# A change to a kernel

A Trainium2 kernel in Tile. Each change is traced through the code before it is run; then its result is given, and at the end why.

## The inputs

From the reference program:

~~~python
kernel_name = 'mk_gnn_resnorm_d1_gnn_128_55a191'
def setup_inputs(seed: int = 0):
    np.random.seed(seed)
    _w = jnp.asarray
    def _rec_inputs():
        import jax
        import jax.numpy as jnp
        _gk = jax.random.key(seed)
        x = -1.785e-05 + 0.08841 * jax.random.normal(jax.random.fold_in(_gk, 1), (50000, 128), jnp.float32)
        _s = jax.random.randint(jax.random.fold_in(_gk, 2), (400000,), 0, 50000, jnp.int32)
        _d = jax.random.randint(jax.random.fold_in(_gk, 3), (400000,), 0, 50000, jnp.int32)
        _loop = jnp.arange(50000, dtype=jnp.int32)
        src = jnp.concatenate([_s, _d, _loop])
        dst = jnp.concatenate([_d, _s, _loop])
        _o = jnp.argsort(dst, stable=True)
        src = src[_o]
        dst = dst[_o]
        edge_type_16 = jax.random.randint(jax.random.fold_in(_gk, 12), (850000,), 0, 16, jnp.int32)
        return x, src, dst, edge_type_16
    x, src, dst, edge_type_16 = _rec_inputs()
    def _L0_gnn_setup():
        import jax, jax.numpy as jnp
        import numpy as np
        N_ENT = 50000
        N_REL = 16
        N_BASES = 8
        H_DIM = 128
        N_EDGES = 800000
        def _rgcn_layer(h, src, dst, rel, basis, w_comp, loop_w, bias):
            W = jnp.einsum('rb,bio->rio', w_comp, basis)
            seg = dst.astype(jnp.int32) * N_REL + rel.astype(jnp.int32)
            agg = jax.ops.segment_sum(h[src], seg, num_segments=N_ENT * N_REL)
            agg = agg.reshape(N_ENT, N_REL, -1)
            msg = jnp.einsum('nri,rio->no', agg, W)
            out = msg + h @ loop_w + bias
            return jax.nn.relu(out)
        key = jax.random.key(seed)
        ks = jax.random.split(key, 12)
        s = 1.0 / np.sqrt(H_DIM)
        inp = {'entity_emb': jax.random.normal(ks[0], (N_ENT, H_DIM), jnp.float32) * s, 'basis1': jax.random.normal(ks[1], (N_BASES, H_DIM, H_DIM), jnp.float32) * s, 'w_comp1': jax.random.normal(ks[2], (N_REL, N_BASES), jnp.float32) * (1.0 / np.sqrt(N_BASES)), 'loop_w1': jax.random.normal(ks[3], (H_DIM, H_DIM), jnp.float32) * s, 'bias1': jnp.zeros((H_DIM,), jnp.float32), 'basis2': jax.random.normal(ks[4], (N_BASES, H_DIM, H_DIM), jnp.float32) * s, 'w_comp2': jax.random.normal(ks[5], (N_REL, N_BASES), jnp.float32) * (1.0 / np.sqrt(N_BASES)), 'loop_w2': jax.random.normal(ks[6], (H_DIM, H_DIM), jnp.float32) * s, 'bias2': jnp.zeros((H_DIM,), jnp.float32), 'src': jax.random.randint(ks[7], (N_EDGES,), 0, N_ENT, jnp.int32), 'dst': jax.random.randint(ks[8], (N_EDGES,), 0, N_ENT, jnp.int32), 'rel_type': jax.random.randint(ks[9], (N_EDGES,), 0, N_REL, jnp.int32)}
        return inp
    _L0_gnn_all = _L0_gnn_setup()
    _L0_gnn_in = {k: v for k, v in _L0_gnn_all.items() if k in ('basis1', 'w_comp1', 'loop_w1', 'bias1', 'basis2', 'w_comp2', 'loop_w2', 'bias2', )}
    del _L0_gnn_all
    return {
        "x": x,
        "src": src,
        "dst": dst,
        "edge_type_16": edge_type_16,
        "L0_gnn_basis1": _L0_gnn_in["basis1"],
        "L0_gnn_w_comp1": _L0_gnn_in["w_comp1"],
        "L0_gnn_loop_w1": _L0_gnn_in["loop_w1"],
        "L0_gnn_bias1": _L0_gnn_in["bias1"],
        "L0_gnn_basis2": _L0_gnn_in["basis2"],
        "L0_gnn_w_comp2": _L0_gnn_in["w_comp2"],
        "L0_gnn_loop_w2": _L0_gnn_in["loop_w2"],
        "L0_gnn_bias2": _L0_gnn_in["bias2"],
    }
~~~

## The kernel

This version passes the check below. Parts that the changes do not touch are left out, as marked.

~~~python
from contextlib import ExitStack
import concourse.bass as bass
import concourse.tile as tile
from concourse import mybir
from concourse._compat import with_exitstack
from concourse.bass import ds
F32 = mybir.dt.float32
I32 = mybir.dt.int32
BF16 = mybir.dt.bfloat16
U8 = mybir.dt.uint8
U16 = mybir.dt.uint16
AF = mybir.ActivationFunctionType
OP = mybir.AluOpType
AX = mybir.AxisListType
PSUM = bass.MemoryType.PSUM
DRAM = bass.MemoryType.DRAM
P = 128
EPR = 850000
ROW = 10
WN = 12
K = P // WN
S = K * WN
RUN = 672
HALF = K // 2
LIVE = HALF * P
BITS = 6
LK = 64
LBITS = 10
FETCH = 2
WIDE = 20
AT = 8
PER = 5
Q = AT // 2
BANK = 512
WEIGHTS = AT * PER * 8
BITS_AT_ONCE = BANK - WEIGHTS
RING = 6
SPANS = (9, 9)
LEAD = 8
THEN = 3
COPIED = 8
HELD = 3
SEMS = 8
LOADED = 32
J = 4
A = 4
NEAR = 128
BATCH = 4
LAG = BATCH + 2
AHEAD = 3
FIRST = 16
EPS = 1e-5
def divisor(n, most):
    return max(d for d in range(1, most + 1) if n % d == 0)
@with_exitstack
def tile_rgcn_resnorm(
    ctx: ExitStack,
    tc: tile.TileContext,
    x: bass.AP,
    edges: bass.AP,
    row_last: bass.AP,
    basis1: bass.AP,
# ... lines 63 to 70 left out
):
    nc = tc.nc
    N, D = x.shape
    NR, NB = w_comp1.shape
    E = edges.shape[1] // 3
    R, M = -(-E // RUN), E - N
    C = -(-M // (K * P))
    NG = -(-R // P)
    GN, NGR = J * P, -(-N // (J * P))
    T = P // NR // 2
    ROWS = list(range(0, 2 * C, P)) if 2 * C <= P else [0, FIRST, *range(P - 8, 2 * C, P)]
    NP = NG * P * LIVE
    def needed(j):
        end = min(2 * C, ROWS[j + 1] if j + 1 < len(ROWS) else 2 * C) * LIVE
        return min(NG - 1, -(-(end + LIVE) * E // (M * RUN * P)) - 1) if j else 0
    assert D == P and N >= P and edges.shape[0] == 1 and AT * NR == P and PER * NB * WN <= BANK and 2 * K * NB + NB * NR + NR + 1 <= WEIGHTS and WN <= NR and T * J <= 2 * K and PER == HALF and S <= P and C >= 4 and M > 0 and N % C == 0 and N % (A * J) == 0 and GN % (A * J) == 0 and T == A and J * D == BANK and C % BATCH == 1 and C > 4 * BATCH and RUN - LK // 2 == LIVE and 2 * C <= NG * P and N <= 1 << 16 and E % ROW == 0
    full, rest = divmod(N, P)
    U = divisor(full, 15)
    assert E < 1 << 24 and 2 * N < 1 << 24
    dram = ctx.enter_context(tc.tile_pool(name="dram", bufs=1, space=DRAM))
    H1 = dram.tile([N, D], F32, name="H1")
    FULL = dram.tile([2 * NP, 2], F32, name="FULL")
    NL = -(-(N + LK) // GN) * GN
    LREL = dram.tile([2 * NL, 1], F32, name="LREL")
    consts = ctx.enter_context(tc.tile_pool(name="consts", bufs=1))
    ps_c = ctx.enter_context(tc.tile_pool(name="ps_c", bufs=1, space=PSUM))
    col = consts.tile([P, P], F32, name="col")
    nc.gpsimd.iota(col, pattern=[[1, P]], base=0, channel_multiplier=0, allow_small_or_imprecise_dtypes=True)
    part = consts.tile([P, 1], F32, name="part")
    nc.gpsimd.iota(part, pattern=[[0, 1]], base=0, channel_multiplier=1, allow_small_or_imprecise_dtypes=True)
    ident = consts.tile([P, P], F32, name="ident")
    nc.vector.tensor_scalar(ident, col, part, None, op0=OP.is_equal)
    fixed = ps_c.tile([P, BANK], F32, name="fixed")
    table = fixed[:, 2 * K * NB : 2 * K * NB + NB * NR].rearrange("p (b r) -> p b r", b=NB)
    of_rel = fixed[:, WEIGHTS - NR - 1 : WEIGHTS]
    nc.vector.tensor_copy(of_rel, col[:, : NR + 1])
    grid = of_rel[:, :WN]
    small = consts.tile([P, 2], F32, name="eps")
    eps, warm = small[:, 0:1], small[:, 1:2]
    nc.vector.memset(eps, EPS)
    nc.scalar.copy(warm, eps)
    COMP, BASIS, LOOP, BIAS = [], [], [], []
    def weighed():
        for n, (basis, w_comp, loop_w, bias) in enumerate(
            ((basis1, w_comp1, loop_w1, bias1), (basis2, w_comp2, loop_w2, bias2))
        ):
            bs = consts.tile([P, NB, D], F32, name=f"basis{n}")
            nc.scalar.dma_start(bs, basis.rearrange("b i o -> i b o"))
            BASIS.append(bs)
            wc = consts.tile([P, NR, NB], F32, name=f"comp{n}")
            nc.scalar.dma_start(
                wc, bass.AP(tensor=w_comp.tensor, offset=w_comp.offset, ap=[[0, P], [NB, NR], [1, NB]])
            )
            COMP.append(wc)
            lw = consts.tile([P, D], F32, name=f"loop{n}")
            nc.scalar.dma_start(lw, loop_w)
            LOOP.append(lw)
            b = consts.tile([P, D], F32, name=f"bias{n}")
            nc.scalar.dma_start(b, bass.AP(tensor=bias.tensor, offset=bias.offset, ap=[[0, P], [1, D]]))
            BIAS.append(b)
    ps_a = ctx.enter_context(tc.tile_pool(name="ps_a", bufs=3, space=PSUM))
    ps_o = ctx.enter_context(tc.tile_pool(name="ps_o", bufs=2, space=PSUM))
    ps_n = ctx.enter_context(tc.tile_pool(name="ps_n", bufs=2, space=PSUM))
    def gather(to, of, idx):
        return nc.gpsimd.indirect_dma_start(
            out=to, out_offset=None, in_=of, in_offset=bass.IndirectOffsetOnAxis(ap=idx, axis=0)
        )
    def turned(h, m, sb):
        tp = ps_o.tile([P, BANK], F32, name="po")
        nc.tensor.transpose(tp[:, :m], h, ident[:m, :m])
        hT = sb.tile([P, P], F32, name="hT")
        nc.scalar.copy(hT[:, :m], tp[:, :m])
        return hT[:, :m]
    def column(j, first, ap):
        return bass.AP(tensor=edges.tensor, offset=edges.offset + j * E + first, ap=ap)
    rows = [consts.tile([P, D], F32, name=f"g{i}") for i in range(RING * PER)]
    came_of = [tc.alloc_semaphore(f"row{i}") for i in range(RING * PER)]
    filled_times = [0] * (RING * PER)
    src = consts.tile([P, 2 * C * HALF], U16, name="src")
    APART = ((nc.sync, mybir.EngineType.SP), (nc.scalar, mybir.EngineType.Activation))
    apart = [
        [consts.tile([P, D], F32, name=f"g{RING * PER + HELD * i + j}") for j in range(HELD)] for i in range(len(APART))
    ]
    came = [[tc.alloc_semaphore(f"came{i}_{j}") for j in range(SEMS)] for i in range(len(APART))]
    uses = [0] * len(APART)
    earliest = (max(SPANS) + LEAD + 1) // 2 + 1
    far = consts.tile([P, len(ROWS), P], I32, name="far")
    def takers():
        of, first = {}, max(SPANS) + LEAD + 6
        for i, span in enumerate(SPANS):
            for q in range(first + span * i // len(SPANS), 2 * C - LEAD, span):
                while q in of:
                    q += 1
                of[q] = i
        return of
    taken_by = takers()
    key = consts.tile([P, 2 * C * HALF], U8, name="key")
    rel = consts.tile([P, 2 * C * HALF], U8, name="rel")
    node4 = consts.tile([P, C], F32, name="node4")
    which = consts.tile([P, C, J], U8, name="which")
    col4 = consts.tile([P, 2 * P], F32, name="col4")
    nc.gpsimd.iota(col4, pattern=[[J, 2 * P]], base=0, channel_multiplier=0, allow_small_or_imprecise_dtypes=True)
    first_of = consts.tile([1, C], F32, name="first_of")
    apart_by = consts.tile([P, 1], F32, name="apart_by")
    bad = consts.tile([1, 1], I32, name="bad")
    squares = consts.tile([P, NG], F32, name="squares")
    odd = consts.tile([P, 1], F32, name="odd")
    picked = consts.tile([P, 5 * NG + len(ROWS) + 2], F32, name="picked")
    ones = consts.tile([P, 1], F32, name="ones")
    place = consts.tile([P, RUN], F32, name="place")
    bit = fixed[:, WEIGHTS:].bitcast(I32)
    spread = [consts.tile([HALF, S], F32, name=f"spread{h}") for h in range(2)]
    twos = consts.tile([2 * T, T], F32, name="twos")
    within = consts.tile([P, 1], F32, name="within")
    odd_i = consts.tile([P, 1], I32, name="odd_i")
# ... lines 186 to 193 left out
    def set_up(pool):
        for h in range(2):
            nc.gpsimd.iota(
                spread[h],
                pattern=[[1, S]],
                base=-h * HALF * WN,
                channel_multiplier=-WN,
                allow_small_or_imprecise_dtypes=True,
            )
            ahead = pool.tile([HALF, S], F32, name="ahead")
            nc.vector.tensor_scalar(ahead, spread[h], 0.0, None, op0=OP.is_ge)
            nc.vector.scalar_tensor_tensor(spread[h], spread[h], float(WN), ahead, op0=OP.is_lt, op1=OP.mult)
        nc.gpsimd.iota(twos, pattern=[[2, T]], base=0, channel_multiplier=-1, allow_small_or_imprecise_dtypes=True)
        fits = pool.tile([2 * T, T], F32, name="fits")
        nc.vector.tensor_scalar(fits, twos, 0.0, None, op0=OP.is_le)
        nc.vector.scalar_tensor_tensor(twos, twos, -1.0, fits, op0=OP.is_ge, op1=OP.mult)
        later = pool.tile([HALF, 1], F32, name="later")
        nc.vector.tensor_scalar(later, part[:HALF], float(HALF), None, op0=OP.add)
        po = ps_o.tile([P, BANK], F32, name="po")
        nc.tensor.matmul(po[:S, :1], spread[0], part[:HALF], start=True, stop=False)
        nc.tensor.matmul(po[:S, :1], spread[1], later, start=False, stop=True)
        nc.vector.scalar_tensor_tensor(within[:S], po[:S, :1], float(-WN), part[:S], op0=OP.mult, op1=OP.add)
        yield
        none = pool.tile([P, NL // P], F32, name="none")
        nc.vector.memset(none, 0.0)
        for h in range(2):
            nc.sync.dma_start(LREL[h * NL : (h + 1) * NL].rearrange("(p k) o -> p (k o)", p=P), none)
        yield
    def read(j, to, first, step, length, by=nc.sync):
        whole = max(0, min(P, (E - length - first) // step + 1))
        at = j * E + first
        if whole:
            by.dma_start(
                to[:whole], bass.AP(tensor=edges.tensor, offset=edges.offset + at, ap=[[step, whole], [1, length]])
            )
        for row in range(whole, P):
            left = min(E - first - row * step, length)
            if left > 0:
                by.dma_start(
                    to[row : row + 1, :left],
                    bass.AP(tensor=edges.tensor, offset=edges.offset + at + row * step, ap=[[left, 1], [1, left]]),
                )
    def closed_up(word, low, last, bits, wanted=None, within=None):
        for b in range(bits):
            step = 1 << b
            end = last - step
            if wanted is not None:
                end = min(end, wanted + (1 << bits) - (2 << b))
            mask, most = (bit, BITS_AT_ONCE) if within is None else (within, RUN)
            for a in range(0, end, most):
                k = min(most, end - a)
                nc.vector.tensor_scalar(
                    mask[:, :k], word[:, a + step : a + step + k], 1 << low + b, None, op0=OP.bitwise_and
# ... lines 247 to 249 left out
    def runs(g, pool, asked):
        r0 = g * P
        m = min(P, R - r0)
        word = pool.tile([P, RUN], I32, name="word")
        d_i = pool.tile([P, RUN + 1], I32, name="d_i")
        r_i = pool.tile([P, RUN], I32, name="r_i")
# ... lines 256 to 263 left out
        s_i = pool.tile([P, RUN], I32, name="s_i")
# ... lines 265 to 271 left out
        first = pool.tile([P, 1], F32, name="run_first")
        nc.vector.tensor_copy(first, d_i[:, 0:1])
        k_f = pool.tile([P, RUN], F32, name="k_f")
        nc.vector.tensor_scalar(k_f, d_i[:, :RUN], first, None, op0=OP.subtract)
        filled = nc.scalar.copy(quarters[:, :, 3], r_i)
        loop = pool.tile([P, RUN], F32, name="loop_f")
        nc.vector.tensor_tensor(loop, d_i[:, 1:], d_i[:, :RUN], op=OP.subtract)
        nc.vector.scalar_tensor_tensor(quarters[:, :, 2], loop, 0.0, k_f, op0=OP.is_equal, op1=OP.mult)
        loops = pool.tile([P, 1], F32, name="loops")
        nc.vector.tensor_tensor(loops, d_i[:, RUN:], d_i[:, 0:1], op=OP.subtract)
        taken = pool.tile([P, 1], F32, name="taken")
        if ends:
            nc.vector.tensor_scalar(taken, part, float(m - 1), float(RUN), op0=OP.is_lt, op1=OP.mult)
            some = pool.tile([P, 1], F32, name="some")
            nc.vector.tensor_scalar(
                some, part, float(m - 1), float(min(RUN, E - (r0 + m - 1) * RUN)), op0=OP.is_equal, op1=OP.mult
            )
            nc.vector.tensor_add(taken, taken, some)
# ... lines 290 to 292 left out
        to = pool.tile([P, 1], F32, name="to")
        nc.vector.scalar_tensor_tensor(to, part, float(RUN), first, op0=OP.mult, op1=OP.subtract)
        nc.vector.tensor_scalar(to, to, float(r0 * RUN), 0.0, op0=OP.add, op1=OP.max)
        to_i = pool.tile([P, 1], I32, name="to_i")
        nc.vector.scalar_tensor_tensor(to_i, to, float(NP - LIVE), apart_by, op0=OP.min, op1=OP.add)
        full = pool.tile([P, LIVE, 2], F32, name="full")
        nc.vector.memset(full, 0.0)
        if g:
            yield
        for h in range(2):
            nc.sync.dma_start(
                FULL[h * NP + r0 * LIVE : h * NP + (r0 + P) * LIVE].rearrange("(p e) w -> p e w", e=LIVE), full
            )
        yield filled
        yield from closed_up(
            word, 16, RUN, BITS, within=None if g else pool.tile([P, RUN], I32, name="l_word")
        )
        real = pool.tile([P, LIVE], F32, name="real")
        nc.vector.tensor_scalar(real, place[:, :LIVE], taken, None, op0=OP.is_lt)
        nc.vector.tensor_tensor(full[:, :, 0], halves[:, :LIVE, 0], real, op=OP.mult)
        both = pool.tile([P, LIVE], F32, name="both")
        nc.vector.scalar_tensor_tensor(
            both, quarters[:, :LIVE, 3], float(1 << 16), quarters[:, :LIVE, 2], op0=OP.mult, op1=OP.add
        )
        nc.vector.scalar_tensor_tensor(full[:, :, 1], both, first, real, op0=OP.add, op1=OP.mult)
        yield
        nc.gpsimd.indirect_dma_start(
# ... lines 320 to 337 left out
        nc.vector.tensor_scalar(
            picked[:, 5 * g + 1 : 5 * g + 2], taken, float(LIVE), None, op0=OP.is_le
        )
        nc.vector.tensor_scalar(
            picked[:, 5 * g + 2 : 5 * g + 3], loops, float((1 << BITS) - 1), None, op0=OP.is_le
        )
        before = [ROWS[j + 1] for j in range(len(ROWS) - 1) if needed(j) < g]
        nc.vector.tensor_scalar(
            picked[0:1, 5 * g + 3 : 5 * g + 4],
            d_i[0:1, 0:1],
            float(r0 * RUN - max(before, default=0) * LIVE),
            None,
            op0=OP.is_le,
        )
        yield
    def loops_of(g, pool, m, d_i, k_f, r_i, loop, loops, asked):
        word = pool.tile([P, RUN], I32, name="l_word")
# ... lines 355 to 361 left out
        rel = pool.tile([P, LK], F32, name="l_rel")
# ... lines 363 to 365 left out
        to = pool.tile([P, 1], I32, name="l_to")
# ... lines 367 to 376 left out
    def rows_of(j, pool):
        r0 = ROWS[j]
        m = (ROWS[j + 1] if j + 1 < len(ROWS) else 2 * C) - r0
        parts = [pool.tile([P, LIVE, 2], F32, name=name) for name in ("full", "parts")]
# ... lines 381 to 388 left out
        srcf = pool.tile([P, LIVE], F32, name="both")
        nc.vector.tensor_tensor(srcf[:m], parts[0][:m, :, 0], parts[1][:m, :, 0], op=OP.add)
        node = pool.tile([P, RUN], I32, name="word")[:, :LIVE]
# ... lines 392 to 394 left out
        def put(of, to):
            at = to[:, r0 * HALF : (r0 + m) * HALF].rearrange("e (r k) -> e k r", k=HALF)
            for k0 in range(0, HALF, BANK // P):
                n = min(BANK // P, HALF - k0)
                tp = ps_a.tile([P, BANK], F32, name="pa")
# ... lines 400 to 413 left out
        begin = pool.tile([P, HALF], F32, name="begin")
        tiles = halves[:m, :, 0].rearrange("p (k e) -> p k e", e=P)
        nc.vector.tensor_copy(begin[:m], tiles[:, :, 0])
        keyf = pool.tile([P, RUN], I32, name="l_word").bitcast(F32)[:, :LIVE]
# ... lines 418 to 423 left out
        if (r0 + m) * LIVE > M:
            last = pool.tile([P, 1], F32, name="last")
# ... lines 426 to 428 left out
            beyond = pool.tile([P, LIVE], F32, name="real")
# ... lines 430 to 433 left out
        relf = pool.tile([P, LIVE], F32, name="relf")
# ... lines 435 to 439 left out
        po = ps_o.tile([P, BANK], F32, name="po")
        nc.tensor.transpose(po[:HALF, :m], begin[:m], ident[:m, :m])
        offs = pool.tile([HALF, P], F32, name="offs")
# ... lines 443 to 447 left out
        po = ps_o.tile([P, BANK], F32, name="po")
        for h in range(2):
            nc.tensor.matmul(po[:S, :cs], spread[h], half[:, :, h], start=h == 0, stop=h == 1)
        at_i = pool.tile([P, P // 2], I32, name="at_i")
        nc.vector.tensor_scalar(at_i[:S, :cs], po[:S, :cs], within[:S], None, op0=OP.add)
        j_i = pool.tile([P, P // 2], I32, name="j_i")
# ... lines 454 to 473 left out
    def count_up(pool):
        last = 5 * NG + len(ROWS)
        off = pool.tile([1, C], F32, name="off_all")
        even = pool.tile([1, C], F32, name="even")
# ... lines 478 to 495 left out
        pick = pool.tile([P, 2], F32, name="pick")
        nc.vector.tensor_reduce(pick[:, 0:1], squares, AX.X, OP.add)
        nc.vector.tensor_reduce(pick[:, 1:2], picked, AX.X, OP.add)
        total = ps_o.tile([P, BANK], F32, name="po")
        nc.tensor.matmul(total[:1, :2], ones[:, 0:1], pick, start=True, stop=True)
        off = pool.tile([1, 2], F32, name="off2")
# ... lines 502 to 506 left out
    def normed(t, k, m, to, sb):
        st = sb.tile([P, k, 6], F32, name="st")
        mv = sb.tile([P, k, 2], F32, name="mv")
# ... lines 510 to 512 left out
        sd = sb.tile([P, k], F32, name="sd")
        nc.scalar.activation(sd[:m], mv[:m, :, 1], AF.Sqrt, bias=eps[:m])
        yield
        rs = sb.tile([P, k], F32, name="rs")
        nc.vector.reciprocal(rs[:m], sd[:m])
        nm = sb.tile([P, k], F32, name="nm")
# ... lines 519 to 522 left out
    def chunked():
        with (
            tc.tile_pool(name="pr", bufs=1) as pr,
            tc.tile_pool(name="hp", bufs=2) as hp,
            tc.tile_pool(name="sb", bufs=3) as sb,
        ):
            def ks(c):
                return min(K, -(-M // P) - c * K)
            ALONE, halves_of = C - BATCH - 1, [None]
            def nodes(g):
                return min(GN, N - g * GN) // J
            def first(g):
                return max(0, -(-(g * GN - NEAR) // (N // C)) - 1)
            def final(g):
                return min(C - 1, ((g + 1) * GN - 1 + NEAR) // (N // C))
            def of_group(of, g):
                return of[g * GN : g * GN + nodes(g) * J, :].rearrange("(p j) d -> p j d", j=J)
            def summed_over(kinds, k):
                terms = hp.tile([P, K, NB, NR], F32, name="terms", bufs=1)[:, :k]
                nc.vector.tensor_tensor(
                    terms,
                    kinds[:, :, None, :].to_broadcast([P, k, NB, NR]),
                    table[:, None, :, :].to_broadcast([P, k, NB, NR]),
                    op=OP.mult,
                )
                return terms
            def told_apart(of, by, width, c, name):
                k = sum(ks(i) for i in range(c, min(c + Q, C)))
                apart = hp.tile([P, Q * K, width], U8, name=name, bufs=1)[:, :k]
                nc.vector.tensor_tensor(
                    apart,
                    of[:, None, :width].to_broadcast([P, k, width]),
                    by[:, c * K : c * K + k, None].to_broadcast([P, k, width]),
                    op=OP.is_equal,
                )
                return apart
            def weights(c):
                if c % Q == 0:
                    kinds_of[0] = told_apart(of_rel, rel, NR, c, "kinds")
                pm = fixed[:, : 2 * K * NB].rearrange("p (k b) -> p k b", b=NB)
                for i in range(c, min(c + 2, C)):
                    at, to = i % Q * K, pm[:, (i - c) * K : (i - c + 1) * K]
                    terms = summed_over(kinds_of[0][:, at : at + ks(i)], ks(i))
                    yield
                    nc.vector.tensor_reduce(to[:, : ks(i)], terms, AX.X, OP.add)
                    weighed_for[i] = to
                    yield
            def ask_loops(g, n):
                end, few = min(N, (g + T) * GN), min(T, NGR - g)
                if n == 0:
                    while stored[0] < min(NG, -(-(end + NEAR) * E // (N * RUN * P))):
                        next(coming)
                    loaded[0] = end
                asked[0] = hp.tile([2 * T, GN], F32, name="lrel", bufs=1)
                nc.sync.dma_start(
                    asked[0][: 2 * few],
                    bass.AP(
                        tensor=LREL.tensor,
                        offset=LREL.offset + g * GN,
                        ap=[[GN, few], [NL, 2], [1, GN]],
                    ),
                )
            def loop_weights(g, n):
                few = min(T, NGR - g)
                of_nodes = asked[0]
                yield
                which_rel = ps_o.tile([P, BANK], F32, name="po")[:, : few * J]
# ... lines 590 to 597 left out
                both = hp.tile([P, T * J, NR], U8, name="both_kinds", bufs=1)
                nc.vector.tensor_tensor(
                    both[:, : few * J],
                    col[:, None, 1 : NR + 1].to_broadcast([P, few * J, NR]),
                    which_rel[:, :, None].to_broadcast([P, few * J, NR]),
                    op=OP.is_equal,
                )
                yield
                lw = hp.tile([P, T * J, NB], F32, name="lw")
                for k in range(0, few * J, K):
                    m = min(K, few * J - k)
                    terms = summed_over(both[:, k : k + m], m)
                    nc.vector.tensor_reduce(lw[:, k : k + m], terms, AX.X, OP.add)
                yield lw.rearrange("p (t j) b -> p j t b", t=T)
            owns = sb.tile([P, A * J, D], F32, name="h_own", bufs=1)
            def load_own(g, groups, of):
                at, end = g % T * (P // T), min((g + groups) * GN, N)
                nc.sync.dma_start(
                    owns[at : at + (end - g * GN) // (A * J)],
                    of[g * GN : end, :].rearrange("(p s) d -> p s d", s=A * J),
                )
            def from_itself(g, of, n):
# ... lines 620 to 632 left out
                po = ps_o.tile([P, BANK], F32, name="po")
                few = P // A
                for i in range(A * J):
                    nc.tensor.transpose(
                        po[:, i * few : i * few + rows_in], h[:, i, :], ident[at : at + rows_in, at : at + rows_in]
                    )
                    if i % (2 * A) == 2 * A - 1:
                        yield
                hT = sb.tile([P, J, P], F32, name="hT", bufs=2)
                nc.scalar.copy(
                    hT.rearrange("d j (p a) -> d a j p", a=A)[:, :, :, :rows_in],
                    po.rearrange("d (a j p) -> d a j p", a=A, j=J)[:, :, :, :rows_in],
                )
                hTs[g] = hT
                yield
                ls = sb.tile([P, J, D], F32, name="ls")
                lss[g] = ls
                few = BANK // D
                if g == 0:
                    nc.vector.tensor_copy(by[:, NB, :], BIAS[n])
                for j in range(J):
                    for b in range(0, NB, few):
                        hb = ps_o.tile([P, BANK], F32, name="po")
                        nc.tensor.matmul(
                            hb[:m],
                            hT[:, j, :m],
                            BASIS[n][:, b : b + few, :].rearrange("p b d -> p (b d)"),
                            start=True,
                            stop=True,
                        )
                        nc.vector.tensor_tensor(
# ... lines 664 to 668 left out
                        if b + few < NB:
                            yield
                    nc.vector.tensor_reduce(ls[:m, j, :], by[:m].rearrange("p b d -> p d b"), AX.X, OP.add)
                    yield
            def slots(c, k, aT, n):
                ps = ps_o.tile([P, BANK], F32, name="po")
                for b in range(NB):
                    nc.tensor.matmul(
                        ps[: k * WN, :D], aT[:, b, : k * WN], BASIS[n][:, b, :], start=b == 0, stop=b == NB - 1
                    )
                if (c - ALONE) % 2 == 0:
                    halves_of[0] = pair_of_slots()
                to = halves_of[0][:, (c - ALONE) % 2]
                yield spread_out(c, to[:, None], ps[:, None, :D])[:, 0]
            def spread_out(c, to, of):
                k, pair = ks(c) * WN, of.shape[1]
                nc.vector.tensor_tensor(
                    to[:k],
                    of[:k, :, None, :].to_broadcast([k, pair, J, D]),
                    which[:k, c : c + pair, :, None].to_broadcast([k, pair, J, D]),
                    op=OP.mult,
                )
                return to
            def pair_of_slots():
                return sb.tile([P, 2, J, D], F32, name="slots", bufs=BATCH // 2)
            def slots_of_batch(c, aT, st, n):
                for _ in range(2):
                    yield
                ps = ps_o.tile([P, BANK], F32, name="po")
                for b in range(NB):
                    nc.tensor.matmul(
                        ps[:, : BATCH * S], BASIS[n][:, b, :], aT[:, b, :], start=b == 0, stop=b == NB - 1
                    )
                yield
                by_slot = sb.tile([P, BATCH * S], F32, name="by_slot", bufs=1)
                nc.scalar.copy(by_slot, ps[:, : BATCH * S])
                for _ in range(NB - 3):
                    yield
                po = ps_o.tile([P, BANK], F32, name="po")
                for q in range(BATCH):
                    nc.tensor.transpose(po[:S, q * P : (q + 1) * P], by_slot[:, q * S : (q + 1) * S], ident)
                    if q == 1:
                        yield
                for q in range(0, BATCH, 2):
                    pair = spread_out(c + q, pair_of_slots(), po[:, q * P : (q + 2) * P].rearrange("s (q d) -> s q d", q=2))
                    st[c + q], st[c + q + 1] = pair[:, 0], pair[:, 1]
                    yield
            def masks_of(c):
                k = ks(c) * WN
                some = [g for g in range(NGR) if first(g) <= c <= final(g)]
                assert len(some) <= 2
                own = sb.tile([P, 2, P], F32, name="own", bufs=2)[:k, : len(some)]
                nc.vector.tensor_scalar(
                    own,
                    col4[:k, : len(some) * P].rearrange("s (g p) -> s g p", p=P),
                    node4[:k, c : c + 1],
                    float(-some[0] * GN),
                    op0=OP.subtract,
                    op1=OP.is_equal,
                )
                return [(g, own[:, i]) for i, g in enumerate(some)]
            def to_nodes(c, n):
                k, ended = ks(c) * WN, []
                of = st.pop(c)
                for g, own in masks.pop(c):
                    m = nodes(g)
                    if c == first(g):
                        sums[g] = ps_n.tile([P, BANK], F32, name="pn")
                        if n:
                            xw = xws[g] = sb.tile([P, J, D], F32, name="xw", bufs=2)
                            nc.sync.dma_start(xw[:m], of_group(x, g))
                    nc.tensor.matmul(
                        sums[g],
                        own,
                        of[:k].rearrange("s j d -> s (j d)"),
                        start=c == first(g),
                        stop=c == final(g),
                    )
                    if c == first(g):
                        hT = hTs.pop(g)
                        for j in range(J):
# ... lines 750 to 755 left out
            def finish(g, n):
                m = nodes(g)
                ls = lss.pop(g)[:m]
                total = sums.pop(g)[:m].rearrange("p (j d) -> p j d", j=J)
                nc.vector.tensor_tensor(total if n else ls, total, ls, op=OP.add)
                if n == 0:
                    yield
                    nc.scalar.activation(ls, ls, AF.Relu)
                    for _ in range(THEN):
                        yield
                    nc.sync.dma_start(of_group(H1, g), ls)
                else:
                    nc.vector.scalar_tensor_tensor(ls, total, 0.0, xws.pop(g)[:m], op0=OP.max, op1=OP.add)
                    yield
                    yield from normed(ls, J, m, ls, sb)
                    for _ in range(THEN):
                        yield
                    nc.sync.dma_start(of_group(out, g), ls)
                yield
            def done(steps):
                for _ in steps:
                    pass
# ... lines 778 to 794 left out
            def later_rows():
                g = 0
                for j in range(1, len(ROWS)):
                    while g < needed(j):
                        g += 1
                        yield from runs(g, pr, lambda: loaded[0])
                        stored[0] = g + 1
                    yield from rows_of(j, pr)
                    ready[0] = j
                while g < NG - 1:
                    g += 1
                    yield from runs(g, pr, lambda: loaded[0])
# ... lines 807 to 810 left out
            for n, of in enumerate((x, H1)):
                weighed_for, kinds_of, own_of = {}, [None], [None]
                aTs, st, hots, masks, sums, lss, xws, hTs, lws, ending = {}, {}, {}, {}, {}, {}, {}, {}, [], []
                by = hp.tile([P, NB + 1, D], F32, name="by", bufs=1)
                def hot_of(c):
                    pm = weighed_for.pop(c)
                    if c % Q == 0:
                        own_of[0] = told_apart(grid, key, WN, c, "own")
                    own = own_of[0][:, c % Q * K :]
                    hot = hp.tile([P, K, NB, WN], F32, name="hot", bufs=3)
                    nc.vector.tensor_tensor(
                        hot[:, : ks(c)],
                        pm[:, : ks(c), :, None].to_broadcast([P, ks(c), NB, WN]),
                        own[:, : ks(c), None, :].to_broadcast([P, ks(c), NB, WN]),
                        op=OP.mult,
                    )
                    return hot
                def sum_up(c):
                    at = c % BATCH * S
                    for st[c] in slots(c, ks(c), aTs[c // BATCH][:, :, at : at + S], n):
                        yield
                def added_in(c):
                    if c < ALONE:
                        return [c - LAG] if c >= LAG else []
                    at = ALONE - LAG + 2 * (c - ALONE)
                    return list(range(at, min(at + 2, C)))
                def own_of_all():
                    for g in range(NGR):
                        while now[0] < min(first(g) + LAG - 5, C - LAG - 2):
                            yield
                        if g == n == 0:
                            ask_loops(g, n)
                        elif g % T == T // 2 and g + T // 2 < NGR:
                            ask_loops(g + T // 2, n)
                        yield from from_itself(g, of, n)
                        made[0] = g + 1
                        if g + T < NGR:
                            load_own(g + T, 1, of)
                    if n == 0:
                        ask_loops(0, 1)
                def add(c):
                    for g in to_nodes(c, n):
                        assert made[0] > g
                        ending.append(finish(g, n))
                def beside(t, c, owning, summing, weighing):
                    for each in copying:
                        next(each, None)
                    if t in (5, 8):
                        next(weighing, None)
                    if t in (4, 9) or c >= ALONE - 3 and t in (0, 2):
                        next(owning, None)
                    if c < ALONE:
                        if t in (1, 3, 6, 9):
                            next(summing, None)
                    elif c == ALONE:
                        for _ in range(2):
                            next(summing, None)
                    elif t == (1 if c == C - 1 else 2):
                        done(summing)
                    if t in (2, 6, 9) and ending:
                        if next(ending[0], 0) == 0:
                            ending.pop(0)
                    if t == (4 if c == C - 1 else 5 if c == ALONE else 8):
                        for one in added_in(c):
                            add(one)
                tiles = -(-M // P)
                def alone(t):
                    return t % PER == PER - 1 and t // PER in taken_by
                def row_by_row(i):
                    by, kind = APART[i]
                    flat = bass.AP(tensor=of.tensor, offset=of.offset, ap=[[1, N * D]]).bitcast(U8)
                    mine = sorted(q for q in taken_by if taken_by[q] == i)
                    for q, before in zip(mine, [mine[0] - SPANS[i], *mine]):
                        while now[1] < before - LEAD:
                            yield
                        steps = PER * (q - before)
                        use = uses[i]
                        uses[i] += 1
                        to, sem, group = apart[i][use % HELD], came[i][use % SEMS], f"rows{i}_{use}"
                        j = max(j for j in range(len(ROWS)) if ROWS[j] <= q)
                        assert n or j <= ready[0]
                        e = 0
                        for step in range(steps):
                            while e < min(P, -(-P * (step + 1) // steps)):
                                if e % LOADED == 0:
                                    _, places = nc.values_load_multi_w_load_instructions(
# ... lines 897 to 908 left out
                            yield
                        held[q * PER + PER - 1] = to, sem, 16 * P * (use // SEMS + 1), group
                        assert now[1] < q
                def place_in_ring(t):
                    turn, k = divmod(n * tiles + t, RING * PER)
                    return k if turn % 2 == 0 else k // PER * PER + PER - 1 - k % PER
                def let_in(dma, sem, group):
                    dma.then_inc(sem, 16)
                    tc.add_to_no_dep_group(group, dma.ins)
                    tc.info.no_tile_sem_insts.add(dma.ins.name)
                def numbers(b):
                    m = min(WIDE, tiles - b * WIDE)
                    if m <= 0:
                        return
                    at = hp.tile([P, WIDE], I32, name="at", bufs=3)[:, :m]
                    made = nc.scalar.copy(at, src[:, b * WIDE : b * WIDE + m])
                    for group in read_by.pop(len(numbered_all) - 3, ()):
                        tc.declare_no_dep(made.ins, group=group, reason="their rows were used before")
                    read_by[len(numbered_all)] = read_now = []
                    numbered_all.append(at)
                    numbered[b] = at, read_now
                def fetch(some):
                    for t in some:
                        if t < tiles:
                            if t % WIDE == WIDE // 2:
                                numbers(t // WIDE + 1)
                            if not alone(t):
                                at, read_now = numbered[t // WIDE]
                                k, group = place_in_ring(t), f"tile{n}_{t}"
                                filled_times[k] += 1
                                let_in(gather(rows[k], of, at[:, t % WIDE : t % WIDE + 1]), came_of[k], group)
                                held[t] = rows[k], came_of[k], 16 * filled_times[k], group
                                read_now.append(group)
                to_take = []
                def taken_out():
                    by_vector = COPIED <= now[0] < C - COPIED
                    (nc.vector.tensor_copy if by_vector else nc.scalar.copy)(*to_take)
                numbered, held = {}, {}
                numbers(0)
                now, made = [0, 0], [0]
                owning = own_of_all()
                copying = [row_by_row(i) for i in range(len(APART))]
                for c in range(C):
                    now[0] = c
                    if n == 0 and c:
                        next(coming, None)
                        while ready[0] + 1 < len(ROWS) and 2 * min(C, c + FETCH + earliest) > ROWS[ready[0] + 1]:
                            next(coming)
                    if c == 0:
                        fetch(range(RING * PER))
                        nc.vector.tensor_copy(table, COMP[n].rearrange("p r b -> p b r"))
                        weighing = weights(0)
# ... lines 961 to 963 left out
                        if n == 0:
                            for _ in range(LBITS + 3):
                                next(first_runs)
                    if c % 2 == 0 and c + 2 < C:
                        weighing = weights(c + 2)
                    hot = hots.pop(c)
                    if c % BATCH == 0:
                        aTs[c // BATCH] = hp.tile([P, NB, BATCH * S], F32, name="aT")
                    aT, place_of = aTs[c // BATCH], c % BATCH * S
                    if c > ALONE:
                        done(summing)
                        summing = sum_up(c - 1)
                    elif c % BATCH == 0:
                        summing = slots_of_batch(c - BATCH, aTs[c // BATCH - 1], st, n) if c else iter(())
                    for k in range(0, K, PER):
                        m = min(PER, ks(c) - k)
                        if m > 0:
                            pa = ps_a.tile([P, BANK], F32, name="pa")
                        for i in range(PER):
                            now[1] = 2 * c + k // PER
                            if i < m:
                                t = c * K + k + i
                                row, sem, count, group = held.pop(t)
                                product = nc.tensor.matmul(
                                    pa[:, i * NB * WN : (i + 1) * NB * WN],
                                    row,
                                    hot[:, k + i].rearrange("e b w -> e (b w)"),
# ... lines 991 to 994 left out
                                tc.declare_no_dep(product.ins, group=group, reason="it waits for their semaphore itself")
                            if i == 0 and c + k:
                                taken_out()
                            if i == m - 1:
                                at = c * K + k + RING * PER
                                fetch(range(at, at + PER))
                                if n == 0 and c == 0 and k == 0:
# ... lines 1002 to 1029 left out
    def summed():
        L1 = dram.tile([N, D], F32, name="L1")
        L2 = dram.tile([N, D], F32, name="L2")
        with tc.tile_pool(name="io", bufs=2) as io, tc.tile_pool(name="sbf", bufs=2) as sb:
            before = io.tile([P, P], F32, name="before", bufs=1)
            nc.vector.tensor_scalar(before, col, part, None, op0=OP.is_lt)
            def components(rl, p, n):
                hot = sb.tile([P, ROW, NR], F32, name="hot")
# ... lines 1038 to 1043 left out
                each = sb.tile([P, ROW, NB, NR], F32, name="each", bufs=1)
# ... lines 1045 to 1050 left out
                comp = sb.tile([P, ROW, NB], F32, name="comp")
                nc.vector.tensor_reduce(comp[:p], each[:p], AX.X, OP.add)
                return comp[:p]
            def load(of, n0, k, m, name):
                t = io.tile([P, U, D], F32, name=name)
                nc.sync.dma_start(t[:m, :k, :], of[ds(n0, k * m), :].rearrange("(j p) d -> p j d", p=m))
                return t
            def looped(h, n, L, m, n0):
                op = ps_n.tile([P, BANK], F32, name="pn")[:, :D]
                nc.tensor.matmul(op[:m], turned(h, m, sb), LOOP[n], start=True, stop=True)
                s = sb.tile([P, D], F32, name="sl")
                nc.vector.tensor_add(s[:m], op[:m], BIAS[n][:m])
                nc.sync.dma_start(L[ds(n0, m), :], s[:m])
            def hidden_looped(s, xt, m, n0):
                t = sb.tile([P, D], F32, name="tf")
                nc.scalar.activation(t[:m], s, AF.Relu)
                nc.sync.dma_start(H1[ds(n0, m), :], t[:m])
                looped(t[:m], 1, L2, m, n0)
            def norm(s, xt, m, n0):
                t = sb.tile([P, D], F32, name="tf")
                nc.vector.scalar_tensor_tensor(t[:m], s, 0.0, xt, op0=OP.max, op1=OP.add)
                for _ in normed(t[:m, None, :], 1, m, t[:m, None, :], sb):
                    pass
                nc.sync.dma_start(out[ds(n0, m), :], t[:m])
            def nodes(of, then, also=None):
                def body(n0, k, m):
                    ht = load(of, n0, k, m, "ht")
                    xt = load(also, n0, k, m, "xf") if also is not None else None
                    for j in range(k):
                        then(ht[:m, j, :], xt[:m, j, :] if xt is not None else None, m, n0 + j * m)
                with tc.For_i(0, full // U, 1) as i:
                    body(i * (U * P), U, P)
                if rest:
                    body(full * P, 1, rest)
            def added(h, n, L):
                def block(r0, p):
                    raw = io.tile([P, 3, ROW], I32, name="raw_f")
# ... lines 1088 to 1092 left out
                    sr = io.tile([P, ROW], I32, name="sr_f")
                    nc.vector.tensor_copy(sr[:p], raw[:p, 0, :])
                    to = io.tile([P, ROW], I32, name="to_f")
                    nc.vector.tensor_copy(to[:p], raw[:p, 1, :])
                    tf = io.tile([P, ROW], F32, name="tf_f")
                    nc.vector.tensor_copy(tf[:p], raw[:p, 1, :])
                    comp = components(raw[:p, 2, :], p, n)
                    for e in range(ROW):
                        g = sb.tile([P, D], F32, name="g_f")
                        gather(g[:p], h, sr[:p, e : e + 1])
                        gT = turned(g[:p], p, sb)
                        msg = sb.tile([P, D], F32, name="msg")
                        for b in range(NB):
                            if b % (BANK // D) == 0:
                                mb = ps_a.tile([P, BANK], F32, name="pa")
# ... lines 1108 to 1121 left out
                        tp = ps_o.tile([P, BANK], F32, name="po")
                        nc.tensor.transpose(tp[:p, :p], at.to_broadcast([p, p]), ident[:p, :p])
                        same = sb.tile([P, P], F32, name="same")
                        nc.vector.tensor_scalar(same[:p, :p], tp[:p, :p], at, None, op0=OP.is_equal)
                        scr = sb.tile([P, P], F32, name="scr_f")
                        nb = sb.tile([P, 1], F32, name="nb")
# ... lines 1128 to 1130 left out
                        late = sb.tile([P, 1], F32, name="late")
                        nc.vector.tensor_scalar(late[:p], nb[:p], 0.0, float(N), op0=OP.is_gt, op1=OP.mult)
                        write = sb.tile([P, 1], I32, name="write")
                        nc.vector.tensor_add(write[:p], late[:p], at)
                        op = ps_n.tile([P, BANK], F32, name="pn")[:, :D]
                        nc.tensor.matmul(op[:p], same[:p, :p], msg[:p], start=True, stop=True)
                        old = sb.tile([P, D], F32, name="old")
                        gather(old[:p], L, to[:p, e : e + 1])
                        new = sb.tile([P, D], F32, name="new")
# ... lines 1140 to 1161 left out
_BASIS = ["basis1", "w_comp1", "loop_w1", "bias1", "basis2", "w_comp2", "loop_w2", "bias2"]
def build(arrays):
    import concourse.bacc as _bacc
    nc = _bacc.Bacc("TRN2", target_bir_lowering=False, num_devices=1)
    args = [
        nc.dram_tensor(name, a.shape, mybir.dt.from_np(a.dtype), kind="ExternalInput").ap()
        for name, a in arrays.items()
    ]
    args.append(nc.dram_tensor("out_0_dram", arrays["in_x_dram"].shape, F32, kind="ExternalOutput").ap())
    with tile.TileContext(nc) as tc:
        tile_rgcn_resnorm(tc, *args)
    return nc
def laid_out(inputs):
    import numpy as np
    src, dst, rel = (np.asarray(inputs[k]).reshape(-1, EPR) for k in ("src", "dst", "edge_type_16"))
    arrays = {
        "x": np.asarray(inputs["x"]),
        "edges": np.concatenate([src, dst, rel], axis=1),
        "row_last": dst[:, -1],
    } | {k: np.asarray(inputs[f"L0_gnn_{k}"]) for k in _BASIS}
    return {f"in_{k}_dram": np.ascontiguousarray(a) for k, a in arrays.items()}
def kernel(**inputs):
    from concourse.bass_utils import run_bass_kernel_spmd as _run
    arrays = laid_out(inputs)
    nc = build(arrays)
    r = _run(nc, [arrays], core_ids=[0])
    return r.results[0]["out_0_dram"]
~~~

## The check

Each version is built for the chip and then run in the instruction-level simulator with its race detector on. The run must end, and the outputs must be finite and agree with the reference within bounds. A version can fail by a data race, a semaphore race, a deadlock, NaN or inf, wrong values, a read of memory that it has not written, or a refusal by the build. The simulator fills memory that was never written with NaN and refuses most reads of bytes that still belong to an earlier tile. Tile gives a tile its slot at its first write; tiles of one tag take their slots in the order in which the code first writes them, while other ready work may be reordered; a deadlock over slots is found when the kernel is built. The race detector takes semaphore waits and drains, with what follows from them, as order. Queue order serves between TensorE's matmuls and transposes, except in the row-tile case below; on another engine it does not order a compute instruction's write after an earlier compute instruction's read, whatever the distance. It also counts as data races, when nothing orders them, two engines on one PSUM bank and 32-partition quadrant, reads included; two matmuls from different row tiles of one tiling mode into one bank and quadrant; and two Pool instructions in which different Q7 cores both read or both write the same 16 partitions, the cores being counted from each operand's start partition. A wait on an engine's compute instruction covers its earlier compute instructions. Most reads of SBUF or PSUM bytes last written under another tensor's name are refused, padding included.

## Change 1, to the kernel above

~~~diff
--- before.py
+++ after.py
@@ -38,6 +38,8 @@
 SPANS = (9, 9)
 LEAD = 8
 THEN = 3
+EARLY = 3
+EARLY_FROM = 24
 COPIED = 8
 HELD = 3
 SEMS = 8
@@ -836,7 +838,7 @@
                     return list(range(at, min(at + 2, C)))
                 def own_of_all():
                     for g in range(NGR):
-                        while now[0] < min(first(g) + LAG - 5, C - LAG - 2):
+                        while now[0] < min(first(g) + LAG - 5, C - LAG - 2) - EARLY:
                             yield
                         if g == n == 0:
                             ask_loops(g, n)
@@ -857,7 +859,7 @@
                         next(each, None)
                     if t in (5, 8):
                         next(weighing, None)
-                    if t in (4, 9) or c >= ALONE - 3 and t in (0, 2):
+                    if t in (4, 9) or t == 7 and EARLY_FROM <= c < EARLY_FROM + 8 * EARLY:
                         next(owning, None)
                     if c < ALONE:
                         if t in (1, 3, 6, 9):
~~~

### Trace

1. Hunks in order.
   - Constants `EARLY = 3` and `EARLY_FROM = 24` are added. No buffer is touched.
   - The wait in `own_of_all` becomes `min(first(g) + LAG - 5, C - LAG - 2) - EARLY`. It moves the tracing of `ask_loops`, `from_itself` and `load_own`, which touch tags `lrel`, `both_kinds`, `lw`, `po`, `hT`, `ls`, `by` and `h_own`.
   - `beside` loses the extra steps at t 0 and 2 from `ALONE - 3`, and gains t == 7 for 24 <= c < 48.

2. Numbers. M = 800000, so C = 625, tiles = 6250 and `ks` is 10 everywhere. ALONE = 620, LAG = 6, GN = 512, NGR = 98, N // C = 80. `first` gives 0, 4, 11 for g = 0, 1, 2, then 612 for 96 and 619 for 97. Group g formerly began at c >= min(first(g) + 1, 617); now at c >= that minus 3.

3. First trip. Does group 0 ask for loops too early? The bound is 1 - 3 = -2, so it starts at c = 0, t = 4 instead of c = 1. `ask_loops(0, 0)` has end = 2048, and ceil(2176 * 850000 / (50000 * 672 * 128)) = 1. It therefore needs run 0 stored. The printed c == 0 block advances `first_runs` by `LBITS + 3` = 13 steps before the tile loop, as many as the ten bits of `loops_of` plus three. The scatter itself and what follows `k == 0` are left out. Printed lines put those 13 steps before t = 4, and no printed line shows the store later. Some risk remains. Tile orders the LREL read after every earlier traced write.

4. Middle asks. Could a later ask pass its stores? `while stored[0] < ...: next(coming)` forces the needed runs inside the ask itself, whatever c is. `loaded[0] = end` is set only afterwards. The next run begins at node 86016 / 17 = 5059 or later, beyond 2048. The formula depends on g and not on time, so it closes there.

5. Does the own generator keep pace at two steps per c? The printed part of `from_itself` yields 2 (transposes) + 1 (hT) + 8 (four j, two each) = 11. `loop_weights` adds at least three in one group of four; lines 620 to 632 are left out. The estimate is about 12 per group, against 6.4 * 2 = 12.8 available. The 24 added steps at t = 7 give catch-up early on.

6. Last trip without the extras. Group 96 may start at 610. It has g % 4 == 0, so about 14 steps, ending near 617. Group 97 then takes about 12 steps and ends near 623.
   - Need for hT of 97: `added_in(622)` is [618, 619], so `hTs.pop(97)` is traced at c = 622, t = 8. The hT appears some three steps after 617, near 619.
   - Need for hT of 96: `to_nodes(612)` at c = 618, long after about 613.
   - `assert made[0] > g`: final(96) = 622, added at c = 624; final(97) = 624, added after `added_in(624)` = [622, 623]. Both are met.
   - `ask_loops(0, 1)` needs one further step, and c = 623 and 624 still provide steps.

7. hT slots, two. Group g writes hT about 6.4g - 2.6. The last reader of g - 2 is `to_nodes(first(g - 2))` at about 6.4g - 8.9. Two slots suffice.

8. ls slots, three. Can the earlier write form a cycle? `ls` of g is first written around 6.4g - 2. The last sum of g - 3 is traced near 6.4g - 5.2, and its `finish` takes up to about three more c. The order in the code may slightly invert. The remaining work of g - 3 is the add, Relu or norm, and a store. None needs `po`, `by` or `ls` of g, and its matmuls were traced earlier. Ready later work may be scheduled first on another engine, so likely no cycle arises.

9. `po`, two slots. The own generator holds one over a yield and the summing generator one. The remaining transposes and the copy or multiplies that free each need no later `po` tile. The t = 7 steps only interleave the same accesses. `by` and `h_own` keep their order inside one generator. `load_own(g + T)` still follows `from_itself(g)`, and Tile orders write after read on owns.

10. Layer 2, n = 1. The earlier group 0 uses `asked[0]` from the end of layer 1, and reads of H1 are tracked in a pool tile, so stores traced in layer 1 come first. `sums`, `masks` and the manual semaphores of `row_by_row` and `fetch` follow `now`, not `owning`. Their counts do not change.

11. Weighing. No operand, shape or space changes. The riskiest access is the LREL read at c = 0, which the 13 `next(first_runs)` calls precede; next is the tail, where `hTs.pop(97)` at c = 622 has about three c to spare. The forecast is a pass, with doubt only over left-out yields.

Verdict before the run: it passes the check (chance of passing: 80 in 100).

### Result

The version deadlocked.

~~~text
DeadlockException: Deadlock detected!
Tile terms_6281 (needed by I-6282, InstTensorTensor from kernel.py::544) is waiting for a slot of tag 'terms' (without tag= or offset=, a tile's tag is its name) of pool 'hp' (bufs=1); all of that tag's slots are held by terms_6264.
If the tiles on a line above must be live at the same time, raise bufs= for their tag or give some of them another tag.
  line 1188, in kernel: nc = build(arrays)
  line 1173, in build: with tile.TileContext(nc) as tc:
~~~

## Trying a fix

The message says that `terms_6281`, first written by I-6282 at kernel.py::544, waits for the only slot of `terms`, held by `terms_6264`. Both `weights` and `loop_weights` call `summed_over`. `loop_weights` reduces each tile in the same step, but `weights` writes its tile at t 5, yields, and reduces it at t 8. Own steps at 4 and 9 stayed outside that interval; the new `t == 7` puts a `loop_weights` step inside it. Its product is then traced before the reduce that frees the slot. That reduce writes `fixed`, which the product reads as `table`, so a bank-level dependency likely closes the cycle. The repair keeps own steps outside the open interval. At t 8 `beside` advances `weighing` first, so the reduce precedes the own step, and no buffer is added.

~~~diff
--- before.py
+++ after.py
@@ -860,5 +860,5 @@
                     if t in (5, 8):
                         next(weighing, None)
-                    if t in (4, 9) or t == 7 and EARLY_FROM <= c < EARLY_FROM + 8 * EARLY:
+                    if t in (4, 9) or t == 8 and EARLY_FROM <= c < EARLY_FROM + 8 * EARLY:
                         next(owning, None)
                     if c < ALONE:
~~~

Own steps now come at 4, 8 and 9, and each `terms` tile of `weights` is reduced before the step at 8. The early start and the 24 added steps remain, and no memory is added. The closest count is `ls`: in layer 1 group 6 first writes it near c = 35, t = 9, just after the store of group 3. Left-out yields, and the tail without its former extra steps, could still expose a second fault; a pass is the likelier result. Chance of passing: 81 in 100.

The patched version passed the check.

The run confirms that moving the added step from t = 7 to t = 8 ends the deadlock; the patched version was not run on a chip. It cures the fault: `beside` advances `weighing` before `owning`, so the reduce is traced first. It gives up only the step's place, keeping the early start and the 24 steps. The `fixed` edge, called likely, stays unproven, and no other printed place needed mending.

## Why change 1 failed

The rule, from the message: a tile waits while the tag's only slot is held. Where that holder's last reader is traced after the waiting write and depends on something behind it, neither can go first.

Before the change the owning steps came at 4 and 9, and late also at 0 and 2, all outside the gap of `if t in (5, 8)`. `loop_weights` reduces each of its own `terms` without a yield between, so it left no open tile to `weights`.

The message does not name the edge that closes the cycle, nor which caller of `summed_over` wrote the waiting tile. The lines that step `loop_weights` are left out, so its place at t = 7 is inferred; the passing patch, which moves only that step, supports it.

On a chip. The build stops while the instructions are being ordered, so no program exists and nothing reaches a chip.

The trace in hindsight. Step 9 went wrong: "The t = 7 steps only interleave the same accesses." It walked `po`, `by` and `h_own` but never the tag `terms`, which step 1 also left out of its list. The line `terms = hp.tile([P, K, NB, NR], F32, name="terms", bufs=1)[:, :k]` and both callers of its helper are printed, so the two yields of `weights` could have been set beside the step numbers.

Step 5 counted the 24 added steps as a gain of pace only and did not ask what each step might trace at t = 7. Step 11 then ranked the LREL read as the riskiest access and left doubt only over left-out yields, while the open interval of `terms` in `weights` could be found in printed lines.

Step 8 rests on "Ready later work may be scheduled first". That holds only if the later reader depends on nothing behind the waiting tile. Step 8 argued this for `ls` and step 9 for `po`; no step argued it for `terms`. The patched version passed with the `ls` slots and the tail of step 6 as the change left them.

To carry over. When a change adds or moves a step of one interleaved generator, list every tag it shares with the others, with its `bufs`. Where a new step's first write would find every slot held by tiles whose last readers are traced later, check that at least one of those tiles can be freed without anything behind that write. With `bufs=1`, keeping the new step outside the interval between another generator's write and its last reader avoids the question.
